# A change to a kernel

A Trainium2 kernel in raw Bass. Each change is traced through the code before it is run; then its result is given, and at the end why.

## The inputs

From the reference program:

~~~python
kernel_name = 'mk_dlrm_tower_d1_rec_r8_c7aa76'
~~~

The reference program's inputs, by name, type and shape:

~~~text
dense_ctx: float32 [1024, 16]
ids: int32 [1024, 32]
tbl_0: float32 [1000, 32]
tbl_1: float32 [125000, 32]
tbl_2: float32 [125000, 32]
tbl_3: float32 [12500, 32]
tbl_4: float32 [1000, 32]
tbl_5: float32 [125000, 32]
tbl_6: float32 [125000, 32]
tbl_7: float32 [1250, 32]
tbl_8: float32 [125000, 32]
tbl_9: float32 [1000, 32]
tbl_10: float32 [125000, 32]
tbl_11: float32 [125000, 32]
tbl_12: float32 [1250, 32]
tbl_13: float32 [1000, 32]
tbl_14: float32 [12500, 32]
tbl_15: float32 [1000, 32]
tbl_16: float32 [1250, 32]
tbl_17: float32 [12500, 32]
tbl_18: float32 [1250, 32]
tbl_19: float32 [1250, 32]
tbl_20: float32 [1250, 32]
tbl_21: float32 [12500, 32]
tbl_22: float32 [1000, 32]
tbl_23: float32 [1250, 32]
tbl_24: float32 [1000, 32]
tbl_25: float32 [1000, 32]
tbl_26: float32 [1000, 32]
tbl_27: float32 [12500, 32]
tbl_28: float32 [1250, 32]
tbl_29: float32 [1250, 32]
tbl_30: float32 [1250, 32]
tbl_31: float32 [12500, 32]
W_top1: float32 [272, 512]
b_top1: float32 [512]
W_top2: float32 [512, 256]
b_top2: float32 [256]
W_top3: float32 [256, 1]
L0_rec_filter_0: float32 [1, 1024, 128]
L0_rec_filter_1: float32 [1, 4096, 128]
~~~

## The kernel

This version passes the check below.

~~~python
import concourse.bass as bass
from concourse import mybir
from contextlib import ExitStack
BATCH, FIELDS, WIDTH, MAPS = 1024, 32, 32, 128
DENSE, HID1, HID2 = 16, 512, 256
P = 128
BATCH_TILES = BATCH // P
TILES = 4
GROUPS_OF_BT = WIDTH // TILES
GROUPS = BATCH_TILES * GROUPS_OF_BT
COLS = TILES * P
DIST = P // FIELDS
BLOCKS = 5
FULL = BLOCKS - 1
SPLIT_BLOCKS = 2
UNIT_H = COLS // MAPS
FILLS = FIELDS // UNIT_H
SLOTS = TILES * FILLS
RING = 4
OWNER = "XVSSVSVS"
DVE_UNITS = OWNER.count("V") * UNIT_H
ACT_BANKS = FILLS - OWNER.count("V")
FOLD_BANKS = OWNER.count("S")
CONTRACT_AT = [5, 9, 14, 19, 25]
TURN_AT = 10
BLOCK_HIGH_AFTER = [0, 5]
FIELDS_AFTER, LAST_HIGH_AFTER, MAPS_AFTER = 7, 21, 26
EARLY_AFTER, TURNED_AFTER = 8, 13
PAIRS_AFTER = [30, 1, 6, 12, 17]
BLOCK_LOW_AFTER = [1, 6]
LAST_LOW_AFTER, SPLIT_AFTER, POOL_MAPS_AFTER = 22, 28, 30
LANES_AFTER, LANES_SUM_AFTER, TOTAL_AFTER, POOL_TOTAL_AFTER = 4, 9, 14, 20
def slots_of(owners, end):
    if end < 0:
        return slots_of(owners, end + SLOTS) - slots_of(owners, SLOTS)
    return sum(OWNER[k % FILLS] in owners for k in range(end))
def positive(count):
    return not isinstance(count, int) or count > 0
def dlrm_tower(nc, dense, ids, tables, w_top1, b_top1, w_top2, b_top2, w_top3, filter0, filter1, out):
    fp32, fp32r, int32 = mybir.dt.float32, mybir.dt.float32r, mybir.dt.int32
    ALU, ACT, AX = mybir.AluOpType, mybir.ActivationFunctionType, mybir.AxisListType
    with ExitStack() as ctx:
        def sb(name, shape, dt=fp32):
            return ctx.enter_context(nc.sbuf_tensor(name, shape, dt))
        def pb(name, dt=fp32):
            return ctx.enter_context(nc.psum_tensor(name, [P, COLS], dt))
        def sem(name):
            return ctx.enter_context(nc.semaphore(name))
        identity = sb("identity", [P, P])
        field_match = sb("field_match", [P, FIELDS])
        pair_filter = sb("pair_filter", [P, FULL - SPLIT_BLOCKS, MAPS])
        split_high = sb("split_high", [P, SPLIT_BLOCKS, MAPS], fp32r)
        split_low = sb("split_low", [P, SPLIT_BLOCKS, MAPS], fp32r)
        last_high = sb("last_high", [P, MAPS], fp32r)
        last_filter = sb("last_filter", [P, MAPS], fp32r)
        takes_high = sb("takes_high", [P, 1])
        takes_low = sb("takes_low", [P, 1])
        filter1_full = sb("filter1_full", [P, FIELDS * MAPS])
        filter1_high = sb("filter1_high", [P, FIELDS * MAPS], fp32r)
        filter1_low = sb("filter1_low", [P, FIELDS * MAPS], fp32r)
        top1 = sb("top1", [P, 3, HID1])
        top2 = sb("top2", [P, HID1 // P, HID2])
        top3 = sb("top3", [P, HID2 // P])
        bias1 = sb("bias1", [P, HID1 // P])
        bias2 = sb("bias2", [P, HID2 // P])
        ids_all = sb("ids_all", [P, BATCH_TILES, FIELDS], int32)
        ids_now = sb("ids_now", [P, FIELDS], int32)
        gathered = sb("gathered", [P, FIELDS, WIDTH])
        embedded = sb("embedded", [P, FIELDS, BATCH_TILES * WIDTH])
        fields = sb("fields", [P, 2, TILES, FIELDS])
        early = sb("early", [P, FIELDS, TILES])
        early_t = sb("early_t", [P, P])
        repeated = sb("repeated", [P, COLS])
        pairs = sb("pairs", [P, BLOCKS, COLS])
        block_high = sb("block_high", [P, COLS], fp32r)
        block_low = sb("block_low", [P, COLS], fp32r)
        last_pairs = sb("last_pairs", [P, COLS], fp32r)
        maps_high = sb("maps_high", [P, 2, COLS], fp32r)
        maps_low = sb("maps_low", [P, 2, COLS], fp32r)
        pooled0 = gathered[:, :, :].rearrange("p f d -> p (f d)")
        lanes = sb("lanes", [P, 2, UNIT_H, COLS])
        lanes_half = sb("lanes_half", [P, 2 * COLS])
        lanes_sum = sb("lanes_sum", [P, COLS])
        scaled = sb("scaled", [P, 2, FOLD_BANKS * COLS])
        setup = scaled[:, :, :].rearrange("p j c -> p (j c)")
        pair_both = setup[:, 0:BLOCKS * 2 * MAPS].rearrange("p (t a n) -> p t a n", t=BLOCKS, a=2)
        pair_sum = setup[:, BLOCKS * 2 * MAPS:BLOCKS * 3 * MAPS].rearrange("p (t n) -> p t n", t=BLOCKS)
        last_low = setup[:, BLOCKS * 3 * MAPS:(BLOCKS * 3 + 1) * MAPS]
        extra = sb("extra", [P, 2, COLS])
        fold1 = sb("fold1", [P, 1024])
        fold2 = sb("fold2", [P, 512])
        fold3 = sb("fold3", [P, 256])
        fold4 = sb("fold4", [P, 2, COLS])
        total = sb("total", [P, COLS])
        pooled0_wide = sb("pooled0_wide", [P, BATCH_TILES * COLS])
        pooled1_wide = filter1_full
        pooled1 = sb("pooled1", [P, BATCH])
        dense_in = sb("dense_in", [P, BATCH_TILES, P])
        in_order = embedded[:, :, :].rearrange("p f c -> p (f c)")
        hidden1 = in_order[:, 0:HID1 // P * BATCH].rearrange("p (k b) -> p k b", b=BATCH)
        hidden2 = in_order[:, HID1 // P * BATCH:(HID1 + HID2) // P * BATCH].rearrange(
            "p (k b) -> p k b", b=BATCH)
        rest = in_order[:, (HID1 + HID2) // P * BATCH:]
        pooled1_t, dense_t = rest[:, 0:BATCH], rest[:, BATCH:2 * BATCH]
        y_row = pooled1[0:1, :]
        inner = [pb(f"inner{i}") for i in range(RING)]
        turned = [pb(f"turned{i}") for i in range(2)]
        maps_sum = [pb(f"maps_sum{i}") for i in range(2)]
        ids_loaded = sem("ids_loaded")
        filter0_loaded = sem("filter0_loaded")
        filter1_loaded = sem("filter1_loaded")
        top_loaded = sem("top_loaded")
        rows_gathered = sem("rows_gathered")
        embedded_ready = sem("embedded_ready")
        stored = sem("stored")
        identity_blank = sem("identity_blank")
        identity_ready = sem("identity_ready")
        match_ready = sem("match_ready")
        blanks_ready = sem("blanks_ready")
        pair_filter_ready = sem("pair_filter_ready")
        high_ready = sem("high_ready")
        low_ready = sem("low_ready")
        ids_ready = sem("ids_ready")
        fields_ready = sem("fields_ready")
        early_ready = sem("early_ready")
        fields_turned = sem("fields_turned")
        turned_copied = sem("turned_copied")
        turned_stored = sem("turned_stored")
        repeated_loaded = sem("repeated_loaded")
        moved_loaded = [sem(f"moved_loaded{t}") for t in range(BLOCKS)]
        pairs_ready = sem("pairs_ready")
        block_high_ready = sem("block_high_ready")
        block_low_ready = sem("block_low_ready")
        last_high_ready = sem("last_high_ready")
        last_low_ready = sem("last_low_ready")
        last_filter_steps = sem("last_filter_steps")
        block_contracted = sem("block_contracted")
        maps_high_ready = sem("maps_high_ready")
        maps_low_ready = sem("maps_low_ready")
        pooled0_added = sem("pooled0_added")
        inner_ready = sem("inner_ready")
        unit_added = sem("unit_added")
        bank_scaled = sem("bank_scaled")
        folded = sem("folded")
        lanes_halved = sem("lanes_halved")
        lanes_summed = sem("lanes_summed")
        pooled_folded = sem("pooled_folded")
        total_ready = sem("total_ready")
        pooled1_added = sem("pooled1_added")
        top_turned = sem("top_turned")
        top_turned_copied = sem("top_turned_copied")
        hidden_summed = sem("hidden_summed")
        hidden_ready = sem("hidden_ready")
        y_summed = sem("y_summed")
        y_ready = sem("y_ready")
        def load_pairs(queue):
            def load(block_, first, count, row, apart):
                src = bass.AP(tensor=filter0.tensor, offset=row * MAPS,
                              ap=[[(FIELDS + 1) * MAPS, count], [apart * MAPS, 2], [1, MAPS]])
                queue.dma_start(pair_both[first:first + count, block_, :, :], src).then_inc(filter0_loaded, 16)
            half = FIELDS // 2
            diagonal = bass.AP(tensor=filter0.tensor, offset=0, ap=[[(FIELDS + 1) * MAPS, FIELDS], [1, MAPS]])
            queue.dma_start(pair_both[0:FIELDS, 0, 0, :], diagonal).then_inc(filter0_loaded, 16)
            for s in range(1, half):
                at = s % DIST * FIELDS
                load(s // DIST, at, FIELDS - s, s, (FIELDS - 1) * s)
                i = FIELDS - s
                load(s // DIST, at + i, s, (FIELDS + 1) * i + FIELDS * (s - FIELDS), (FIELDS - 1) * (FIELDS - s))
            for copy in range(4):
                load(FULL, copy * half, half, half, (FIELDS - 1) * half)
        PAIR_LOADS = 1 + 2 * (FIELDS // 2 - 1) + 4
        mlp_steps = [(half, layer, o) for half in range(2) for layer, outs in ((1, HID1), (2, HID2))
                     for o in range(outs // P)]
        spare = nc.dram_tensor("spare", (2, 2 * FIELDS, COLS), fp32, kind="Internal").ap()
        block = ctx.enter_context(nc.Block())
        @block.sync
        def _(sp):
            sp.dma_start(ids_all[:, :, :], ids.rearrange("(t p) f -> p t f", p=P)).then_inc(ids_loaded, 16)
            sp.dma_start(filter1_full[:, :].rearrange("m (h n) -> m h n", h=FIELDS),
                         filter1.rearrange("o (h m) n -> m (o h) n", m=MAPS)).then_inc(filter1_loaded, 16)
            sp.wait_ge(blanks_ready, 2)
            load_pairs(sp)
            sp.wait_ge(blanks_ready, 4)
            for k in range(2):
                sp.dma_start(top1[:, k, :], w_top1[k * P:(k + 1) * P, :]).then_inc(top_loaded, 16)
            sp.dma_start(top1[0:DENSE, 2, :], w_top1[2 * P:2 * P + DENSE, :]).then_inc(top_loaded, 16)
            sp.dma_start(top2[:, :, :], w_top2.rearrange("(k p) n -> p k n", p=P)).then_inc(top_loaded, 16)
            sp.dma_start(top3[:, :], w_top3.rearrange("(k p) n -> p (k n)", p=P),
                         allow_slow_non_contiguous=True).then_inc(top_loaded, 16)
            sp.dma_start(bias1[:, :], b_top1.rearrange("(k p) -> p k", p=P),
                         allow_slow_non_contiguous=True).then_inc(top_loaded, 16)
            sp.dma_start(bias2[:, :], b_top2.rearrange("(k p) -> p k", p=P),
                         allow_slow_non_contiguous=True).then_inc(top_loaded, 16)
            sp.dma_start(dense_in[:, :, 0:DENSE],
                         dense.rearrange("(t p) f -> p t f", p=P)).then_inc(top_loaded, 16)
            def spread_group(G, par):
                base = spare[par, 0, 0:1]
                def rows(first, step, count):
                    return bass.AP(tensor=base.tensor, offset=base.offset + first * COLS,
                                   ap=[[step * COLS, count], [COLS, FIELDS], [1, COLS]])
                def write(copy):
                    sp.dma_start(spare[par, copy * FIELDS:(copy + 1) * FIELDS, :].rearrange(
                        "f (j s) -> (f j) s", s=P), early_t[:, :]).then_inc(turned_stored, 16)
                sp.wait_ge(turned_copied, G + 1)
                write(0)
                if positive(G):
                    sp.wait_ge(block_contracted, (G - 1) * BLOCKS + 1)
                write(1)
                sp.wait_ge(turned_stored, (G + 1) * 32)
                for t in range(FULL):
                    if t and positive(G):
                        sp.wait_ge(block_contracted, (G - 1) * BLOCKS + (t + 1))
                    sp.dma_start(pairs[:, t, :], rows(DIST * t, 1, DIST)).then_inc(moved_loaded[t], 16)
                if positive(G):
                    sp.wait_ge(pairs_ready, G * BLOCKS)
                sp.dma_start(repeated[:, :], rows(0, 0, DIST)).then_inc(repeated_loaded, 16)
                if positive(G):
                    sp.wait_ge(last_low_ready, G)
                sp.dma_start(pairs[0:2 * FIELDS, FULL, :], rows(DIST * FULL, 0, 2)).then_inc(moved_loaded[FULL], 16)
            def batch_tile(bt, more):
                for g in range(GROUPS_OF_BT):
                    spread_group(bt * GROUPS_OF_BT + g, g % 2)
            batch_tile(0, True)
            with sp.Fori(1, BATCH_TILES) as bt:
                sp.wait_ge(rows_gathered, (bt + 1) * (16 * FIELDS))
                sp.dma_start(embedded[:, :, bass.ds(bt * WIDTH, WIDTH)],
                             gathered[:, :, :]).then_inc(embedded_ready, 16)
                batch_tile(bt, True)
            sp.wait_ge(y_ready, 2)
            sp.dma_start(out.rearrange("b o -> o b"), y_row[0:1, :]).then_inc(stored, 16)
            sp.wait_ge(stored, 16)
        @block.gpsimd
        def _(pool):
            nc.gpsimd.memset(identity[:, :], 1.0).then_inc(identity_blank, 1)
            pool.wait_ge(identity_blank, 1)
            nc.gpsimd.affine_select(out=identity[:, :], in_=identity[:, :], compare_op=ALU.is_equal,
                                    fill=0.0, base=0, pattern=[[-1, P]],
                                    channel_multiplier=1).then_inc(identity_ready, 1)
            def next_ids(bt):
                pool.wait_ge(ids_ready, bt) if positive(bt) else None
                nc.gpsimd.tensor_copy(ids_now[:, :], ids_all[:, bass.ds(bt, 1), :].rearrange(
                    "p t f -> p (t f)")).then_inc(ids_ready, 1)
                pool.wait_ge(ids_ready, bt + 1)
            def gather(f, landing):
                pool.indirect_dma_start(landing[:, f, 0:WIDTH], None, tables[f][:, :],
                                        bass.IndirectOffsetOnAxis(ap=ids_now[:, f:f + 1], axis=0)
                                        ).then_inc(rows_gathered, 16)
            def fold_tile(group, j, par):
                tile = group * TILES + j
                pool.wait_ge(bank_scaled, group * (TILES * ACT_BANKS) + (j + 1) * ACT_BANKS)
                if positive(tile):
                    pool.wait_ge(folded, tile * 4)
                nc.gpsimd.tensor_tensor(fold1[:, :], scaled[:, j % 2, 0:1024], scaled[:, j % 2, 1024:2048],
                                        ALU.add).then_inc(folded, 1)
                pool.wait_ge(folded, tile * 4 + 1)
                nc.gpsimd.tensor_tensor(fold2[:, :], fold1[:, 0:512], fold1[:, 512:1024],
                                        ALU.add).then_inc(folded, 1)
                pool.wait_ge(folded, tile * 4 + 2)
                nc.gpsimd.tensor_tensor(fold3[:, :], fold2[:, 0:256], fold2[:, 256:512],
                                        ALU.add).then_inc(folded, 1)
                pool.wait_ge(folded, tile * 4 + 3)
                if positive(group - 1):
                    pool.wait_ge(total_ready, group - 1)
                nc.gpsimd.tensor_tensor(fold4[:, par, j * MAPS:(j + 1) * MAPS], fold3[:, 0:MAPS],
                                        fold3[:, MAPS:2 * MAPS], ALU.add).then_inc(folded, 1)
            def batch_tile(bt, more):
                if more:
                    pool.wait_ge(rows_gathered, (bt + 1) * (16 * FIELDS))
                    if positive(bt):
                        pool.wait_ge(embedded_ready, bt * 16)
                    next_ids(bt + 1)
                for g in range(GROUPS_OF_BT):
                    for j in range(TILES):
                        fold_tile(bt * GROUPS_OF_BT + g, j, g % 2)
                        n = g * TILES + j
                        for f in range(3 * n // 2, 3 * (n + 1) // 2):
                            if more and f < FIELDS:
                                gather(f, gathered)
            pool.wait_ge(ids_loaded, 16)
            next_ids(0)
            for f in range(FIELDS):
                gather(f, embedded)
            batch_tile(0, True)
            with pool.Fori(1, BATCH_TILES - 1) as bt:
                batch_tile(bt, True)
            batch_tile(BATCH_TILES - 1, False)
        @block.scalar
        def _(act):
            act.wait_ge(filter1_loaded, 16)
            nc.scalar.activation(filter1_high[:, :], filter1_full[:, :], ACT.Copy).then_inc(high_ready, 1)
            act.wait_ge(pair_filter_ready, 1)
            nc.scalar.activation(split_high[:, :, :], pair_sum[:, 0:SPLIT_BLOCKS, :],
                                 ACT.Copy).then_inc(high_ready, 1)
            nc.scalar.activation(last_high[:, :], pair_sum[:, FULL, :], ACT.Copy).then_inc(high_ready, 1)
            def rows_of(G):
                return embedded[:, :, bass.ds(G * TILES, TILES)].rearrange("p f j -> p j f")
            def fields_can_be_taken(G):
                if positive(G // GROUPS_OF_BT):
                    act.wait_ge(embedded_ready, G // GROUPS_OF_BT * 16)
                if positive(G - 1):
                    act.wait_ge(unit_added, (G - 1) * (TILES * DVE_UNITS))
                    act.wait_ge(bank_scaled, (G - 1) * (TILES * ACT_BANKS))
            def take_fields(G, par):
                nc.scalar.activation(fields[:, par, :, :], rows_of(G), ACT.Copy).then_inc(fields_ready, 1)
            def early_can_be_taken(G):
                if positive(G // GROUPS_OF_BT):
                    act.wait_ge(embedded_ready, G // GROUPS_OF_BT * 16)
                if positive(G):
                    act.wait_ge(fields_turned, G)
            def take_early(G):
                nc.scalar.activation(early[:, :, :], embedded[:, :, bass.ds(G * TILES, TILES)],
                                     ACT.Copy).then_inc(early_ready, 1)
            def take_block_high(G, t):
                act.wait_ge(pairs_ready, G * BLOCKS + (t + 1))
                if positive(G * BLOCKS + t):
                    used = G * BLOCKS + t if t else (G - 1) * BLOCKS + SPLIT_BLOCKS
                    act.wait_ge(block_contracted, used)
                nc.scalar.activation(block_high[:, :], pairs[:, t, :], ACT.Copy).then_inc(block_high_ready, 1)
            def take_last_high(G):
                act.wait_ge(pairs_ready, (G + 1) * BLOCKS)
                if positive(G):
                    act.wait_ge(block_contracted, G * BLOCKS)
                nc.scalar.activation(last_pairs[0:2 * FIELDS, :], pairs[0:2 * FIELDS, FULL, :],
                                     ACT.Copy).then_inc(last_high_ready, 1)
            def take_turned(G):
                act.wait_ge(fields_turned, G + 1)
                if positive(G):
                    act.wait_ge(turned_stored, G * 32)
                nc.scalar.activation(early_t[:, :], turned[0][:, 0:P], ACT.Copy).then_inc(turned_copied, 1)
            def take_maps(G, par):
                act.wait_ge(block_contracted, (G + 1) * BLOCKS)
                if positive(G - 1):
                    act.wait_ge(inner_ready, (G - 1) * SLOTS)
                nc.scalar.activation(maps_high[:, par, :], maps_sum[par][:, :],
                                     ACT.Relu).then_inc(maps_high_ready, 1)
            def group(G, par, more1, more2):
                for k in range(SLOTS):
                    j, b = k // FILLS, k % FILLS
                    if OWNER[b] == "V":
                        continue
                    if b == 0 and positive(G * TILES + (j - 1)):
                        act.wait_ge(folded, G * (TILES * 4) + ((j - 2) * 4 + 1))
                        act.wait_ge(unit_added, G * (TILES * DVE_UNITS) + ((j - 2) * DVE_UNITS + UNIT_H))
                    if more1 and k == FIELDS_AFTER:
                        fields_can_be_taken(G + 1)
                    if more2 and k == EARLY_AFTER:
                        early_can_be_taken(G + 2)
                    act.wait_ge(inner_ready, G * SLOTS + (k + 1))
                    for c in range(UNIT_H):
                        h = b * UNIT_H + c
                        if OWNER[b] == "X":
                            dst = extra[:, j % 2, c * MAPS:(c + 1) * MAPS]
                        else:
                            at = OWNER[:b].count("S") * COLS + c * MAPS
                            dst = scaled[:, j % 2, at:at + MAPS]
                        last = nc.scalar.activation(dst, inner[k % RING][:, c * MAPS:(c + 1) * MAPS],
                                                    ACT.Copy, scale=fields[:, par, j, h:h + 1])
                    last.then_inc(bank_scaled, 1)
                    if more1 and k == FIELDS_AFTER:
                        take_fields(G + 1, 1 - par)
                    if more1 and k == LAST_HIGH_AFTER:
                        take_last_high(G + 1)
                    if more1 and k == MAPS_AFTER:
                        take_maps(G + 1, 1 - par)
                    if more1 and k in BLOCK_HIGH_AFTER:
                        take_block_high(G + 1, BLOCK_HIGH_AFTER.index(k))
                    if more2 and k == EARLY_AFTER:
                        take_early(G + 2)
                    if more2 and k == TURNED_AFTER:
                        take_turned(G + 2)
            act.wait_ge(rows_gathered, 16 * FIELDS)
            take_early(0)
            take_fields(0, 0)
            take_turned(0)
            early_can_be_taken(1)
            take_early(1)
            take_turned(1)
            for t in range(SPLIT_BLOCKS):
                take_block_high(0, t)
            take_last_high(0)
            take_maps(0, 0)
            group(0, 0, True, True)
            group(1, 1, True, True)
            with act.Fori(1, GROUPS // 2 - 1) as pair:
                group(pair * 2, 0, True, True)
                group(pair * 2 + 1, 1, True, True)
            group(GROUPS - 2, 0, True, False)
            group(GROUPS - 1, 1, False, False)
            act.wait_ge(top_loaded, 16 * 8)
            for n, (half, layer, o) in enumerate(mlp_steps):
                act.wait_ge(hidden_summed, n + 1)
                dst, bias = (hidden1, bias1) if layer == 1 else (hidden2, bias2)
                nc.scalar.activation(dst[:, o, half * 512:(half + 1) * 512], inner[n % RING][:, :],
                                     ACT.Relu, bias=bias[:, o:o + 1]).then_inc(hidden_ready, 1)
            for half in range(2):
                act.wait_ge(y_summed, half + 1)
                nc.scalar.activation(y_row[0:1, half * 512:(half + 1) * 512], turned[half][0:1, :],
                                     ACT.Copy).then_inc(y_ready, 1)
        @block.vector
        def _(dve):
            nc.vector.memset(pair_both[:, 0, 1, :], 0.0).then_inc(blanks_ready, 1)
            nc.vector.memset(pair_both[:, FULL, :, :], 0.0).then_inc(blanks_ready, 1)
            dve.wait_ge(identity_ready, 1)
            nc.vector.tensor_reduce(field_match[:, :], identity[:, :].rearrange("p (q f) -> p f q", f=FIELDS),
                                    AX.X, ALU.add).then_inc(match_ready, 1)
            dve.wait_ge(match_ready, 1)
            nc.vector.tensor_reduce(takes_high[:, :], field_match[:, 0:FIELDS // 2], AX.X,
                                    ALU.add).then_inc(last_filter_steps, 1)
            nc.vector.tensor_reduce(takes_low[:, :], field_match[:, FIELDS // 2:FIELDS], AX.X,
                                    ALU.add).then_inc(last_filter_steps, 1)
            nc.vector.memset(dense_in[:, :, :], 0.0).then_inc(blanks_ready, 1)
            nc.vector.memset(top1[:, 2, :], 0.0).then_inc(blanks_ready, 1)
            nc.vector.memset(last_pairs[2 * FIELDS:P, :].bitcast(fp32), 0.0).then_inc(last_filter_steps, 1)
            nc.vector.memset(pooled0_wide[:, :], 0.0).then_inc(pooled0_added, 1)
            dve.wait_ge(high_ready, 1)
            nc.vector.tensor_tensor(filter1_low[:, :], filter1_full[:, :],
                                    filter1_high[:, :].bitcast(fp32), ALU.subtract).then_inc(low_ready, 1)
            dve.wait_ge(low_ready, 1)
            nc.vector.memset(pooled1_wide[:, :], 0.0).then_inc(pooled1_added, 1)
            dve.wait_ge(filter0_loaded, 16 * PAIR_LOADS)
            nc.vector.tensor_tensor(pair_sum[:, :, :], pair_both[:, :, 0, :], pair_both[:, :, 1, :],
                                    ALU.add).then_inc(pair_filter_ready, 1)
            if SPLIT_BLOCKS < FULL:
                kept = pair_both[:, SPLIT_BLOCKS:FULL, :, :]
                nc.vector.tensor_tensor(pair_filter[:, :, :], kept[:, :, 0, :], kept[:, :, 1, :],
                                        ALU.add).then_inc(pair_filter_ready, 1)
            dve.wait_ge(high_ready, 2)
            dve.wait_ge(pair_filter_ready, 1)
            nc.vector.tensor_tensor(split_low[:, :, :], pair_sum[:, 0:SPLIT_BLOCKS, :],
                                    split_high[:, :, :].bitcast(fp32), ALU.subtract).then_inc(low_ready, 1)
            dve.wait_ge(high_ready, 3)
            nc.vector.tensor_tensor(last_low[:, :], pair_sum[:, FULL, :], last_high[:, :].bitcast(fp32),
                                    ALU.subtract).then_inc(last_filter_steps, 1)
            dve.wait_ge(last_filter_steps, 4)
            nc.vector.tensor_scalar(last_low[:, :], last_low[:, :], takes_low[:, 0:1], None,
                                    ALU.mult).then_inc(last_filter_steps, 1)
            dve.wait_ge(last_filter_steps, 5)
            nc.vector.scalar_tensor_tensor(out=last_filter[:, :], in0=last_high[:, :].bitcast(fp32),
                                           scalar=takes_high[:, 0:1], in1=last_low[:, :],
                                           op0=ALU.mult, op1=ALU.add).then_inc(last_filter_steps, 1)
            def make_pairs(G, t):
                rows = slice(0, P if t < FULL else 2 * FIELDS)
                dve.wait_ge(repeated_loaded, (G + 1) * 16)
                dve.wait_ge(moved_loaded[t], (G + 1) * 16)
                nc.vector.tensor_tensor(pairs[rows, t, :], pairs[rows, t, :], repeated[rows, :],
                                        ALU.mult).then_inc(pairs_ready, 1)
            def take_block_low(G, t):
                dve.wait_ge(block_high_ready, G * SPLIT_BLOCKS + (t + 1))
                if positive(G * BLOCKS + t):
                    used = G * BLOCKS + t if t else (G - 1) * BLOCKS + SPLIT_BLOCKS
                    dve.wait_ge(block_contracted, used)
                nc.vector.tensor_tensor(block_low[:, :], pairs[:, t, :], block_high[:, :].bitcast(fp32),
                                        ALU.subtract).then_inc(block_low_ready, 1)
            def take_last_low(G):
                dve.wait_ge(last_high_ready, G + 1)
                rows = slice(FIELDS, 2 * FIELDS)
                nc.vector.tensor_tensor(last_pairs[rows, :], pairs[rows, FULL, :],
                                        last_pairs[rows, :].bitcast(fp32), ALU.subtract).then_inc(last_low_ready, 1)
            def split_maps(G, par):
                dve.wait_ge(maps_high_ready, G + 1)
                nc.vector.scalar_tensor_tensor(out=maps_low[:, par, :], in0=maps_sum[par][:, :], scalar=0.0,
                                               in1=maps_high[:, par, :].bitcast(fp32), op0=ALU.max,
                                               op1=ALU.subtract).then_inc(maps_low_ready, 1)
            def pool_maps(G, par):
                dve.wait_ge(maps_high_ready, G + 1)
                dve.wait_ge(pooled0_added, G + 1)
                acc = pooled0_wide[:, bass.ds(G // GROUPS_OF_BT * COLS, COLS)]
                nc.vector.scalar_tensor_tensor(out=acc, in0=maps_sum[par][:, :], scalar=0.0, in1=acc,
                                               op0=ALU.max, op1=ALU.add).then_inc(pooled0_added, 1)
            def halve_lanes(G, par):
                dve.wait_ge(unit_added, (G + 1) * (TILES * DVE_UNITS))
                nc.vector.tensor_tensor(lanes_half[:, :].rearrange("p (a n) -> p a n", a=2),
                                        lanes[:, par, 0:2, :], lanes[:, par, 2:4, :],
                                        ALU.add).then_inc(lanes_halved, 1)
            def sum_lanes(G):
                dve.wait_ge(lanes_halved, G + 1)
                nc.vector.tensor_tensor(lanes_sum[:, :], lanes_half[:, 0:COLS], lanes_half[:, COLS:2 * COLS],
                                        ALU.add).then_inc(lanes_summed, 1)
            def sum_total(G, par):
                dve.wait_ge(lanes_summed, G + 1)
                dve.wait_ge(folded, (G + 1) * (TILES * 4))
                nc.vector.tensor_tensor(total[:, :], lanes_sum[:, :], fold4[:, par, :],
                                        ALU.add).then_inc(total_ready, 1)
            def pool_total(G):
                dve.wait_ge(total_ready, G + 1)
                dve.wait_ge(pooled1_added, G + 1)
                acc = pooled1_wide[:, bass.ds(G // GROUPS_OF_BT * COLS, COLS)]
                nc.vector.scalar_tensor_tensor(out=acc, in0=total[:, :], scalar=0.0, in1=acc,
                                               op0=ALU.max, op1=ALU.add).then_inc(pooled1_added, 1)
            def group(G, par, more1, more2, folds=(), fold=None):
                folds = list(folds)
                for k in range(SLOTS):
                    j, b = k // FILLS, k % FILLS
                    if OWNER[b] != "V":
                        continue
                    n_before = OWNER[:b].count("V") * UNIT_H
                    if n_before == 0:
                        dve.wait_ge(bank_scaled, G * (TILES * ACT_BANKS) + (j * ACT_BANKS + 1))
                        if positive(G - 1):
                            dve.wait_ge(lanes_halved, G - 1)
                    dve.wait_ge(inner_ready, G * SLOTS + (k + 1))
                    for c in range(UNIT_H):
                        h = b * UNIT_H + c
                        acc = lanes[:, par, c, j * MAPS:(j + 1) * MAPS]
                        before = extra[:, j % 2, c * MAPS:(c + 1) * MAPS] if n_before == 0 else acc
                        if n_before:
                            dve.wait_ge(unit_added, G * (TILES * DVE_UNITS)
                                        + (j * DVE_UNITS + n_before + c - UNIT_H + 1))
                        nc.vector.scalar_tensor_tensor(out=acc, in0=inner[k % RING][:, c * MAPS:(c + 1) * MAPS],
                                                       scalar=fields[:, par, j, h:h + 1], in1=before,
                                                       op0=ALU.mult, op1=ALU.add).then_inc(unit_added, 1)
                    if folds and k not in (LANES_AFTER, LANES_SUM_AFTER, TOTAL_AFTER, POOL_TOTAL_AFTER):
                        wide, narrow, bt = folds.pop(0)
                        fold(wide, narrow, bt, bt + 1)
                    if positive(G) and k == LANES_AFTER:
                        halve_lanes(G - 1, 1 - par)
                    if positive(G) and k == LANES_SUM_AFTER:
                        sum_lanes(G - 1)
                    if positive(G) and k == TOTAL_AFTER:
                        sum_total(G - 1, 1 - par)
                    if positive(G) and k == POOL_TOTAL_AFTER:
                        pool_total(G - 1)
                    if more1 and k in PAIRS_AFTER[1:]:
                        make_pairs(G + 1, PAIRS_AFTER.index(k))
                    if more1 and k in BLOCK_LOW_AFTER:
                        take_block_low(G + 1, BLOCK_LOW_AFTER.index(k))
                    if more1 and k == LAST_LOW_AFTER:
                        take_last_low(G + 1)
                    if more1 and k == SPLIT_AFTER:
                        split_maps(G + 1, 1 - par)
                    if more1 and k == POOL_MAPS_AFTER:
                        pool_maps(G + 1, 1 - par)
                    if more2 and k == PAIRS_AFTER[0]:
                        make_pairs(G + 2, 0)
            for t in range(BLOCKS):
                make_pairs(0, t)
                if t < SPLIT_BLOCKS:
                    take_block_low(0, t)
            take_last_low(0)
            split_maps(0, 0)
            pool_maps(0, 0)
            make_pairs(1, 0)
            group(0, 0, True, True)
            group(1, 1, True, True)
            with dve.Fori(1, GROUPS // 2 - 1) as pair:
                group(pair * 2, 0, True, True)
                group(pair * 2 + 1, 1, True, True)
            def fold_pooled(wide, narrow, first, end):
                v = wide[:, first * COLS:end * COLS].rearrange("p (t j n) -> p t n j", j=TILES, n=P)
                nc.vector.tensor_reduce(narrow[:, first * P:end * P].rearrange("p (t n) -> p t n", n=P), v,
                                        AX.X, ALU.add).then_inc(pooled_folded, 1)
            def copy_turned(half):
                for src, dst in ((0, pooled1_t), (1, dense_t)):
                    dve.wait_ge(top_turned, half * 2 + src + 1)
                    nc.vector.tensor_copy(dst[:, half * 512:(half + 1) * 512],
                                          turned[src][:, :]).then_inc(top_turned_copied, 1)
            group(GROUPS - 2, 0, True, False)
            dve.wait_ge(pooled0_added, GROUPS + 1)
            half_tiles = BATCH_TILES // 2
            group(GROUPS - 1, 1, False, False,
                  [(wide, narrow, bt) for wide, narrow in ((pooled0_wide, pooled0), (pooled1_wide, pooled1))
                   for bt in range(half_tiles)], fold_pooled)
            copy_turned(0)
            halve_lanes(GROUPS - 1, 1)
            fold_pooled(pooled0_wide, pooled0, half_tiles, BATCH_TILES)
            sum_lanes(GROUPS - 1)
            fold_pooled(pooled1_wide, pooled1, half_tiles, BATCH_TILES - 1)
            sum_total(GROUPS - 1, 1)
            pool_total(GROUPS - 1)
            dve.wait_ge(pooled1_added, GROUPS + 1)
            fold_pooled(pooled1_wide, pooled1, BATCH_TILES - 1, BATCH_TILES)
            copy_turned(1)
        @block.tensor
        def _(pe):
            def turn_fields(G):
                pe.wait_ge(early_ready, G + 1)
                if positive(G):
                    pe.wait_ge(turned_copied, G)
                nc.tensor.transpose(turned[0][:, 0:P], early[:, :, :].rearrange("p f j -> p (f j)"),
                                    identity[:, :]).then_inc(fields_turned, 1)
            def contract(G, t, par):
                if t == 0 and positive(G - 1):
                    pe.wait_ge(maps_low_ready, G - 1)
                    pe.wait_ge(pooled0_added, G)
                if t < SPLIT_BLOCKS:
                    pe.wait_ge(block_low_ready, G * SPLIT_BLOCKS + (t + 1))
                    nc.tensor.matmul(maps_sum[par][:, :], split_high[:, t, :], block_low[:, :],
                                     start=(t == 0), stop=False)
                    nc.tensor.matmul(maps_sum[par][:, :], split_low[:, t, :], block_high[:, :],
                                     start=False, stop=False)
                    last = nc.tensor.matmul(maps_sum[par][:, :], split_high[:, t, :], block_high[:, :],
                                            start=False, stop=False)
                else:
                    pe.wait_ge(pairs_ready, G * BLOCKS + (t + 1))
                    last = nc.tensor.matmul(maps_sum[par][:, :], pair_filter[:, t - SPLIT_BLOCKS, :], pairs[:, t, :],
                                            start=(t == 0), stop=False)
                last.then_inc(block_contracted, 1)
            def contract_last(G, par):
                pe.wait_ge(last_low_ready, G + 1)
                nc.tensor.matmul(maps_sum[par][:, :], last_filter[:, :], last_pairs[:, :], start=False,
                                 stop=True).then_inc(block_contracted, 1)
            def group(G, par, more1, more2):
                pe.wait_ge(maps_low_ready, G + 1)
                for k in range(SLOTS):
                    j, b = k // FILLS, k % FILLS
                    if more1 and k in CONTRACT_AT[:FULL]:
                        contract(G + 1, CONTRACT_AT.index(k), 1 - par)
                    if more1 and k == CONTRACT_AT[FULL]:
                        contract_last(G + 1, 1 - par)
                    if more2 and k == TURN_AT:
                        turn_fields(G + 2)
                    if positive(G * SLOTS + (k - RING + 1)):
                        if OWNER[(k - RING) % FILLS] == "V":
                            pe.wait_ge(unit_added, G * (TILES * DVE_UNITS)
                                       + slots_of("V", k - RING + 1) * UNIT_H)
                        else:
                            pe.wait_ge(bank_scaled, G * (TILES * ACT_BANKS) + slots_of("SX", k - RING + 1))
                    high = maps_high[:, par, j * P:(j + 1) * P]
                    low = maps_low[:, par, j * P:(j + 1) * P]
                    cols = slice(b * COLS, (b + 1) * COLS)
                    y = inner[k % RING]
                    nc.tensor.matmul(y[:, :], low, filter1_high[:, cols], start=True, stop=False)
                    nc.tensor.matmul(y[:, :], high, filter1_low[:, cols], start=False, stop=False)
                    nc.tensor.matmul(y[:, :], high, filter1_high[:, cols], start=False,
                                     stop=True).then_inc(inner_ready, 1)
            pe.wait_ge(identity_ready, 1)
            turn_fields(0)
            turn_fields(1)
            pe.wait_ge(pair_filter_ready, 2)
            pe.wait_ge(low_ready, 2)
            for t in range(FULL):
                contract(0, t, 0)
            pe.wait_ge(last_filter_steps, 6)
            contract_last(0, 0)
            group(0, 0, True, True)
            group(1, 1, True, True)
            with pe.Fori(1, GROUPS // 2 - 1) as pair:
                group(pair * 2, 0, True, True)
                group(pair * 2 + 1, 1, True, True)
            group(GROUPS - 2, 0, True, False)
            group(GROUPS - 1, 1, False, False)
            pe.wait_ge(top_loaded, 16 * 8)
            pe.wait_ge(unit_added, GROUPS * TILES * DVE_UNITS)
            pe.wait_ge(bank_scaled, GROUPS * TILES * ACT_BANKS)
            for half in range(2):
                pe.wait_ge(pooled_folded, 8 + 3 * half)
                if half:
                    pe.wait_ge(top_turned_copied, 2)
                for src in range(2):
                    for j in range(TILES):
                        bt = half * TILES + j
                        a = pooled1[:, bt * P:(bt + 1) * P] if src == 0 else dense_in[:, bt, :]
                        last = nc.tensor.transpose(turned[src][:, j * P:(j + 1) * P], a, identity[:, :])
                    last.then_inc(top_turned, 1)
                pe.wait_ge(top_turned_copied, 2 * (half + 1))
                cols = slice(half * 512, (half + 1) * 512)
                for n, (of_half, layer, o) in enumerate(mlp_steps):
                    if of_half != half:
                        continue
                    if n >= RING:
                        pe.wait_ge(hidden_ready, n - RING + 1)
                    if layer == 1:
                        terms = [(top1[:, k, o * P:(o + 1) * P], rhs[:, cols])
                                 for k, rhs in enumerate((pooled0, pooled1_t, dense_t))]
                    else:
                        pe.wait_ge(hidden_ready, n - o)
                        terms = [(top2[:, k, o * P:(o + 1) * P], hidden1[:, k, cols]) for k in range(HID1 // P)]
                    for k, (w, x) in enumerate(terms):
                        last = nc.tensor.matmul(inner[n % RING][:, :], w, x, start=(k == 0),
                                                stop=(k == len(terms) - 1))
                    last.then_inc(hidden_summed, 1)
            for half in range(2):
                pe.wait_ge(hidden_ready, len(mlp_steps) // 2 * (half + 1))
                for k in range(HID2 // P):
                    last = nc.tensor.matmul(turned[half][0:1, :], top3[:, k:k + 1],
                                            hidden2[:, k, half * 512:(half + 1) * 512],
                                            start=(k == 0), stop=(k == HID2 // P - 1))
                last.then_inc(y_summed, 1)
_INS = (["dense_ctx", "ids"] + [f"tbl_{f}" for f in range(FIELDS)]
        + ["W_top1", "b_top1", "W_top2", "b_top2", "W_top3", "L0_rec_filter_0", "L0_rec_filter_1"])
def kernel(**inputs):
    import numpy as _np
    import concourse.bacc as _bacc
    from concourse import mybir as _mybir
    from concourse.bass_utils import run_bass_kernel_spmd as _run
    nc = _bacc.Bacc("TRN2", target_bir_lowering=False, num_devices=1)
    arrays, ap = {}, {}
    for name in _INS:
        a = _np.ascontiguousarray(inputs[name])
        arrays[f"in_{name}"] = a
        ap[name] = nc.dram_tensor(f"in_{name}", a.shape, _mybir.dt.from_np(a.dtype), kind="ExternalInput").ap()
    out = nc.dram_tensor("out_y", (BATCH, 1), _mybir.dt.float32, kind="ExternalOutput").ap()
    dlrm_tower(nc, ap["dense_ctx"], ap["ids"], [ap[f"tbl_{f}"] for f in range(FIELDS)], ap["W_top1"],
               ap["b_top1"], ap["W_top2"], ap["b_top2"], ap["W_top3"], ap["L0_rec_filter_0"],
               ap["L0_rec_filter_1"], out)
    r = _run(nc, [arrays], core_ids=[0])
    return r.results[0]["out_y"]
~~~

## The check

Each version is built for the chip and then run in the instruction-level simulator with its race detector on. The run must end, and the outputs must be finite and agree with the reference within bounds. A version can fail by a data race, a semaphore race, a deadlock, NaN or inf, wrong values, a read of memory that it has not written, or a refusal by the build. The simulator fills memory that was never written with NaN and refuses most reads of bytes that still belong to an earlier tile.

## Change 1, to the kernel above

~~~diff
--- before.py
+++ after.py
@@ -21,15 +21,15 @@
 DVE_UNITS = OWNER.count("V") * UNIT_H
 ACT_BANKS = FILLS - OWNER.count("V")
 FOLD_BANKS = OWNER.count("S")
-CONTRACT_AT = [5, 9, 14, 19, 25]
+CONTRACT_AT = [7, 11, 15, 20, 25]
 TURN_AT = 10
-BLOCK_HIGH_AFTER = [0, 5]
+BLOCK_HIGH_AFTER = [0, 7]
 FIELDS_AFTER, LAST_HIGH_AFTER, MAPS_AFTER = 7, 21, 26
 EARLY_AFTER, TURNED_AFTER = 8, 13
-PAIRS_AFTER = [30, 1, 6, 12, 17]
-BLOCK_LOW_AFTER = [1, 6]
-LAST_LOW_AFTER, SPLIT_AFTER, POOL_MAPS_AFTER = 22, 28, 30
-LANES_AFTER, LANES_SUM_AFTER, TOTAL_AFTER, POOL_TOTAL_AFTER = 4, 9, 14, 20
+PAIRS_AFTER = [30, 1, 12, 17, 20]
+BLOCK_LOW_AFTER = [4, 9]
+LAST_LOW_AFTER, SPLIT_AFTER, POOL_MAPS_AFTER = 22, 28, 12
+LANES_AFTER, LANES_SUM_AFTER, TOTAL_AFTER, POOL_TOTAL_AFTER = 6, 14, 20, 25
 def slots_of(owners, end):
     if end < 0:
         return slots_of(owners, end + SLOTS) - slots_of(owners, SLOTS)
@@ -528,8 +528,8 @@
                         take_last_low(G + 1)
                     if more1 and k == SPLIT_AFTER:
                         split_maps(G + 1, 1 - par)
-                    if more1 and k == POOL_MAPS_AFTER:
-                        pool_maps(G + 1, 1 - par)
+                    if k == POOL_MAPS_AFTER:
+                        pool_maps(G, par)
                     if more2 and k == PAIRS_AFTER[0]:
                         make_pairs(G + 2, 0)
             for t in range(BLOCKS):
@@ -538,7 +538,6 @@
                     take_block_low(0, t)
             take_last_low(0)
             split_maps(0, 0)
-            pool_maps(0, 0)
             make_pairs(1, 0)
             group(0, 0, True, True)
             group(1, 1, True, True)
@@ -555,13 +554,14 @@
                     nc.vector.tensor_copy(dst[:, half * 512:(half + 1) * 512],
                                           turned[src][:, :]).then_inc(top_turned_copied, 1)
             group(GROUPS - 2, 0, True, False)
-            dve.wait_ge(pooled0_added, GROUPS + 1)
+            dve.wait_ge(pooled0_added, GROUPS)
             half_tiles = BATCH_TILES // 2
             group(GROUPS - 1, 1, False, False,
                   [(wide, narrow, bt) for wide, narrow in ((pooled0_wide, pooled0), (pooled1_wide, pooled1))
                    for bt in range(half_tiles)], fold_pooled)
             copy_turned(0)
             halve_lanes(GROUPS - 1, 1)
+            dve.wait_ge(pooled0_added, GROUPS + 1)
             fold_pooled(pooled0_wide, pooled0, half_tiles, BATCH_TILES)
             sum_lanes(GROUPS - 1)
             fold_pooled(pooled1_wide, pooled1, half_tiles, BATCH_TILES - 1)
~~~

### Trace

1. The hunks, in order.
 - Constants: PE contraction slots become [7,11,15,20,25]. ACT's high halves come after 0 and 7. `make_pairs` comes after [30,1,12,17,20], the low halves after [4,9], `pool_maps` after 12. The lane chain comes after 6, 14, 20, 25. Buffers: `pairs`, `block_high`, `block_low`, `maps_sum`, `lanes*`, `total`.
 - `group` on DVE: `pool_maps(G, par)` replaces `pool_maps(G + 1, 1 - par)` and loses `more1`.
 - Prologue: `pool_maps(0, 0)` is removed.
 - Tail: the wait on `pooled0_added` drops to `GROUPS`, and a wait for `GROUPS + 1` appears before the second-half fold.

2. Are the new indices slots of the right engine? UNIT_H = 4, FILLS = 8, SLOTS = 32. In `OWNER`, V stands at b = 1, 4, 6, so DVE slots are 1,4,6,9,12,14,17,20,22,25,28,30. Every new DVE index is in that list. ACT slots include 0 and 7. Nothing is silently skipped by `continue`.

3. The last group's folds run at DVE slots outside {6,14,20,25}: 1,4,9,12,17,22,28,30. That is eight slots for eight folds, and PE's `pe.wait_ge(pooled_folded, 8 + 3 * half)` counts exactly eight for half 0.

4. Does each `pool_maps` still happen once? Every group runs slot 12, and the condition is only `k == POOL_MAPS_AFTER`, so G = 0..63 gives 64 calls. With the memset, `pooled0_added` ends at 65. Call G waits for G+1 and raises to G+2: G=0 waits 1 (memset), G=30 waits 31, G=63 waits 64. The read-modify-write chain of `pooled0_wide` holds.

5. `maps_sum[par]` now stays live longer. Could PE overwrite it before `pool_maps(G)` reads it? The next writer is `contract(G+2, 0, par)` at PE group G+1, slot 7. It runs `pe.wait_ge(pooled0_added, G)` with argument G+2, and G+2 is reached only after `pool_maps(G)`. For `contract(2,0)` the wait is 2: memset plus `pool_maps(0)`. `contract(1,0)` skips the wait, and `maps_sum[1]` is fresh. During group G, slot 12, PE writes the other bank. ACT's read of this bank ended before `maps_high_ready` G+1, for which `pool_maps` waits. The Trainium skill's PSUM page makes same-bank access by two engines an error; these semaphores keep the two apart.

6. Could that PE wait deadlock, pooling being later? `contract(G+1,0)` in PE group G wants G+1, which is `pool_maps(G-1)` in DVE group G-1, slot 12. That needs `maps_high_ready` G and inner slots of group G-1, all issued before PE reaches group G. No cycle.

7. Block 0 and block 1 across three engines, in group G.
 - ACT slot 0: high(G+1,0) wants `pairs_ready` 5(G+1)+1, made by DVE group G-1, slot 30, after its t=4 at slot 20. It also wants contract(G,1).
 - DVE slot 4: low 0 follows.
 - PE slot 7: contract 0; slots up to 6 are already issued, enough for DVE slot 4.
 - ACT slot 7: high 1 wants pairs 5(G+1)+2 (DVE slot 1) and `block_contracted` 5(G+1)+1. Inner slot 7 itself lies after contract 0 on PE, so this closes.
 - DVE slot 9: low 1; PE slot 11: contract 1, with slots up to 10 issued.

 Overwriting `block_high` with block 1 waits for contract 0, which waited for low 0, so neither reader is overtaken. The next group's high 0 waits for contract(G+1,1).

8. Remaining blocks. PE slot 15 wants pairs 5(G+1)+3, from DVE slot 12, with slots up to 14 issued. PE slot 20 wants +4, from DVE slot 17, with slots up to 19 issued. `make_pairs(G+1,4)` at DVE slot 20 precedes ACT's `take_last_high` after slot 21, DVE's low at 22 and PE's slot 25. DVE slot 20 needs inner 20, and PE's slot 20 waits for pairs from DVE slot 17. The chain runs forwards.

9. SP's loads. `spread_group(G+2)` waits in order for contracts (G+1,0..3) at PE slots 7, 11, 15, 20, then `pairs_ready` 5(G+2) at DVE slot 20, then `last_low_ready` G+2 at slot 22. `make_pairs(G+2,0)` at DVE slot 30 needs the `repeated` load, sent after DVE slot 20. No wait points past its consumer. `repeated` is reloaded only after all five products of G+1, and `pairs[:, t, :]` only after its own contraction. `spare[par]` rows are rewritten after the previous spread waited for all products of the group that read them. The first trip, spread 1, wants `pairs_ready` 5, met before `make_pairs(1,0)`.

 At batch tile edges the embedded copy for bt follows spread 8bt-1, whose last wait is `last_low_ready` 8bt-1, from DVE group 8bt-3, slot 22. ACT needs that copy at group 8bt-2, slot 8. In order.

10. The lane chain. `halve_lanes(G-1)` at slot 6 writes `lanes_half`; its earlier reader `sum_lanes(G-2)` ran at group G-1 slot 14 and was waited for by `sum_total` at slot 20. `lanes[1-par]` is next written in group G+1, slot 1, behind `lanes_halved` G. `lanes_sum` is rewritten at slot 14, after `pool_total(G-2)` waited for `total_ready` at slot 25 of the group before. `total` is rewritten at slot 20 of group G, after its reader at slot 25 of G-1. No `pooled1_added` wait lies between, but DVE is strict FIFO by the skill's TensorE page, and later `unit_added` waits within the interval cover instructions issued after that reader.

11. GpSimd's `fold4`: the fold of group G waits `total_ready` G-1, `sum_total(G-2)`, DVE group G-1 slot 20. `sum_total(G-1)` in turn waits `folded` 16G, which needs group G-1's banks. ACT at group G, slot 24 waits for `folded` 16G+5, needing `sum_total(G-2)`, already passed. No loop.

12. Tail. After group 62 the counter is 1+63 = 64 = `GROUPS`, so the lowered wait is met; 65 there would have hung. In group 63 the folds of `pooled0_wide` take tiles 0–3, last updated by G = 31, while `pool_maps(63)` writes tile 7. `pooled1_wide` folds likewise take tiles finished by G = 31, and `pool_total(62)` at slot 25 writes tile 7. The new wait for 65 stands before the fold of tiles 4–7. `pooled0` aliases `gathered`, whose last DMA read is behind `embedded_ready`, for which ACT waited by group 56.

13. Weighing: no fault was found. The riskiest new access is the late read of `maps_sum[par]` in `pool_maps(G)` beside the next contraction; `pe.wait_ge(pooled0_added, G)` closes it. The operands keep their engines and shapes. The forecast is a pass.

Verdict before the run: it passes the check (chance of passing: 93 in 100).

### Result

The version passed the check.

## Why change 1 passed

A near version deadlocked:

~~~text
DeadlockException: Deadlock detected!
simulate(): machine quiescent with 48 timeline(s) still parked — deadlock:
  core 0 I-2145: parked on SemWait { wait: SyncWait { sync_type: semaphore, id: 138, ant_name: Some("bank_scaled"), wait_mode: sem_ge_imm, wait_value: Some(1265), wait_reg: None }, receive_overhead_ns: 8 }
  core 0 I-3058: parked on SemWait { wait: SyncWait { sync_type: semaphore, id: 136, ant_name: Some("inner_ready"), wait_mode: sem_ge_imm, wait_value: Some(2022), wait_reg: None }, receive_overhead_ns: 8 }
[cut]
~~~

From that version to this one:

~~~diff
--- before.py
+++ after.py
@@ -555,5 +555,5 @@
                                           turned[src][:, :]).then_inc(top_turned_copied, 1)
             group(GROUPS - 2, 0, True, False)
-            dve.wait_ge(pooled0_added, GROUPS + 1)
+            dve.wait_ge(pooled0_added, GROUPS)
             half_tiles = BATCH_TILES // 2
             group(GROUPS - 1, 1, False, False,
@@ -562,4 +562,5 @@
             copy_turned(0)
             halve_lanes(GROUPS - 1, 1)
+            dve.wait_ge(pooled0_added, GROUPS + 1)
             fold_pooled(pooled0_wide, pooled0, half_tiles, BATCH_TILES)
             sum_lanes(GROUPS - 1)
~~~

The easiest place to break was the tail. `pool_maps` now runs inside its own group, so before group 63 `pooled0_added` holds one memset plus calls 0 to 62, that is 64. `dve.wait_ge(pooled0_added, GROUPS)` asks for exactly 64. The 65th increment comes from `pool_maps(63)` at slot 12 of the last group, and `dve.wait_ge(pooled0_added, GROUPS + 1)` now stands after that group and before tiles 4–7 are folded.

The near version kept `GROUPS + 1` ahead of the group, so DVE waited for its own later instruction. The printed values fit. `inner_ready` 2022 is 63·32+6, ACT's slot 5. PE had issued slots 0 to 4 and at slot 5 needs DVE's units of slot 1. `bank_scaled` 1265 is 1260+5, GpSimd's first fold of group 63. The parked DVE wait is in the cut part of the message. The diff identifies it: the repair only lowers that wait and adds a later one, and an added wait cannot release a queue.

Elsewhere `pe.wait_ge(pooled0_added, G)` keeps the next contraction off `maps_sum[par]` until the later read is done. The deciding rule comes from the code: an in-order queue cannot wait for an increment that it issues later.

The trace in hindsight. The forecast was right. Step 12 decided it: the count after group 62 is 1+63 = 64, and "65 there would have hung" is what the near run shows. Steps 4 and 5 close the other real risk, the later read of `maps_sum[par]`: `contract(G+2, 0, par)` waits for G+2, reached only by `pool_maps(G)`. One clause of step 9 is too wide: `pairs[:, t, :]` is reloaded after its own contraction only for t = 0 to 3. Block 4 waits for `last_low_ready` instead, which may come before `contract_last`; this is safe because `contract_last` reads `last_pairs`, not `pairs`. Recounted: twelve DVE slots, eight folds, 64 calls, 65 increments. The pass settles for the simulator the reuse of `total` in step 10, which had no direct semaphore; it does not settle it for the chip.

To carry over. When an increment moves from one loop iteration to a later one, recount every absolute wait on that semaphore outside the loop, and check that no queue waits for an increment it issues afterwards.
